# A change to a kernel

A Trainium2 kernel in raw Bass. Each change is traced through the code before it is run; then its result is given, and at the end why.

## The inputs

From the reference program:

~~~python
kernel_name = 'mk_vit_tower_d1_tok_img1024_r4_3a5fec'
~~~

The reference program's inputs, by name, type and shape:

~~~text
x: float32 [32, 3, 96, 96]
L0_tok_W_lin: float32 [256, 768]
L0_tok_b_lin: float32 [256]
L0_tok_class_token: float32 [1, 1, 256]
L0_tok_position_embeddings: float32 [1, 37, 256]
L0_attn_Wq: float32 [256, 256]
L0_attn_Wk: float32 [256, 256]
L0_attn_Wv: float32 [256, 256]
L0_attn_Wc: float32 [256, 256]
L0_ffn_w1: float32 [1024, 256]
L0_ffn_conv_w: float32 [1024, 1, 3]
L0_ffn_conv_b: float32 [1024]
L0_ffn_w2: float32 [256, 1024]
~~~

## The kernel

This version passes the check below. Parts that the changes do not touch are left out, as marked.

~~~python
import concourse.bass as bass
from concourse import mybir
from contextlib import ExitStack
def vit_tower(nc: bass.Bass, x, w_lin, b_lin, cls, pos, wq, wk, wv, wc, w1, conv_w, conv_b, w2, out):
    fp32 = mybir.dt.float32
    fp32r = mybir.dt.float32r
    bf16 = mybir.dt.bfloat16
    ALU = mybir.AluOpType
    ACT = mybir.ActivationFunctionType
    AX = mybir.AxisListType
    P = 128
    B, C, H, W = x.shape
    D, F = w_lin.shape
    HID = w1.shape[0]
    PS = 16
    HP, WP = H // PS, W // PS
    L = HP * WP + 1
    KF = F // P
    KD = D // P
    KH = HID // P
    HB = 16
    NHALF = B // HB
    TI = P // L
    SIZES = [8, 9, 9, 6]
    assert sum(SIZES) == B
    G = len(SIZES)
    FIRST = [sum(SIZES[:g]) for g in range(G)]
    T = [n * L for n in SIZES]
    TILES = [[(i * L, min(TI, n - i) * L) for i in range(0, n, TI)] for n in SIZES]
    NT = [len(tiles) for tiles in TILES]
    DONE = [sum(NT[:g]) for g in range(G + 1)]
    TM, NTM = max(T), max(NT)
    R = TI * L
    EPS_LN, EPS_K, EPS_Q = 1e-5, 1e-6, 1e-5
    ROUND = 1.5 * 2.0 ** 23
    QMAX = 127.0
    BANK = 512
    NPAIR = 4
    BY_POOL = (1, 3)
    def tiles(name, g):
        return [(name + "01", g)] + [(name + "2", g)] * (NT[g] > 2)
    def step_uses(g):
        f, e = g - 1, g - 2
        up, down, nxt = f >= 0, e >= 0, g + 1 < G
        use = [("v", g)] + (tiles("f2_", g - 3) if g >= 3 else []) + [("q", g)]
        use += [("emb01", g + 1)] * (nxt and g > 0) + [("xqT", f)] * up + [("w2T",)] * (g == 1)
        use += [("scale", e)] * down + [("x", 1, k) for k in range(KF)] * (g == 0)
        use += [("emb2", g + 1)] * (nxt and NT[min(g + 1, G - 1)] > 2)
        use += [("w1T",)] * (g == 0) + [("f1", f, i) for i in range(KH // 2 - 1)] * up + tiles("wc", g)
        use += [("f1", f, KH // 2 - 1)] * up + (tiles("f2_", e) if g == G - 1 else [])
        return use + [("hnT", g + 1), ("k", g + 1)] * nxt
    ring = [("lin", 0), ("lin", 1)] + [("x", 0, k) for k in range(KF)]
    ring += tiles("emb", 0) + [("emb01", 1), ("wsum",), ("hnT", 0), ("k", 0)]
    ring += [u for g in range(G) for u in step_uses(g)]
    ring += [("xqT", G - 1)] + [("f1", G - 1, i) for i in range(KH // 2)]
    ring += [("scale", G - 2), ("scale", G - 1)] + tiles("f2_", G - 2) + tiles("f2_", G - 1)
    pair_of = {key: n % NPAIR for n, key in enumerate(ring)}
    before = {key: ring[n - NPAIR] for n, key in enumerate(ring) if n >= NPAIR}
    with ExitStack() as ctx:
        def sb(name, shape, dt=fp32):
            return ctx.enter_context(nc.sbuf_tensor(name, shape, dt))
        def channels(name, k, dt=fp32, at=None, pitch=None):
            flat = sb(name, [P, k * TM], dt)[:, :] if at is None else at.bitcast(dt)
            if pitch:
                return lambda g: flat[:, :k * pitch].rearrange("p (k t) -> p k t", k=k)[:, :, :T[g]]
            return lambda g: flat[:, :k * T[g]].rearrange("p (k t) -> p k t", k=k)
        def sem(name):
            return ctx.enter_context(nc.semaphore(name))
        x_flat = sb("x_flat", [P, C * PS * W])
        x_sb = x_flat[:HB * HP, :].rearrange("p (c m) -> p c m", c=C)
        x_r = sb("x_r", [HB * HP, C, WP, PS * PS])
        lin_sb = sb("lin_sb", [P, KD, F])
        linT = sb("linT", [P, KF, D])
        wq_sb, wk_sb, wv_sb, wc_sb = (sb(n, [P, KD, D]) for n in ("wq_sb", "wk_sb", "wv_sb", "wc_sb"))
        w1q = sb("w1q", [P, KH, D], bf16)
        w2q = sb("w2q", [P, KD, HID], bf16)
        w1T = sb("w1T", [P, KD, KH, P], fp32r)
        w2T = sb("w2T", [P, KH, D], bf16)
        cw_sb = sb("cw_sb", [P, KH, 3])
        cb_sb = sb("cb_sb", [P, KH])
        pos_sb = sb("pos_sb", [R, D])
        add_sb = sb("add_sb", [R, D])
        ident = sb("ident", [P, P])
# ... lines 84 to 127 left out
        even = [t + t % 2 for t in T]
        xq_parts = [sb(name, [P, KD * max(even)], fp32r) for name in ("xq_hi", "xq_lo")]
        hi_padded, lo_padded = (
            lambda g, flat=flat: flat[:, :KD * even[g]].rearrange("p (k t) -> p k t", k=KD) for flat in xq_parts)
        xq_hi, xq_lo = (lambda g, part=part: part(g)[:, :, :T[g]] for part in (hi_padded, lo_padded))
        y_flat = sb("y", [P, KH * TM])
        y = channels("y", KH, fp32, y_flat[:, :], TM)
        act_h = channels("act_h", KH, fp32, x_flat[:, 2 * KD * TM:(2 * KD + KH) * TM], TM)
        hmax = sb("hmax", [P, TM])
        hmax_a = kv_sb(SIZES.index(max(SIZES)))[:, 0, :]
        amax2 = sb("amax2", [R, NTM])
        amc2 = sb("amc2", [R, NTM])
        inv2 = sb("inv2", [R, NTM])
        step2 = sb("step2", [R, 2, NTM])
        s_rep = sb("s_rep", [R, NTM, P])
        s_row = sb("s_row", [P, TM])
        z_flat = sb("z", [P, KH * TM])
        z = channels("z", KH, fp32, z_flat[:, :], TM)
        w1_sb = z_flat[:, :KH * D]
# ... lines 147 to 150 left out
        act_of, z_of, q2_of = ([buf(g) for g in range(G - 1)] + [channels("", KH, dt, at)(G - 1)] for buf, dt, at in (
            (act_h, fp32, last[0]), (z, fp32, last[1]), (q2, bf16, last[2])))
        pairs = [ctx.enter_context(nc.psum_tensor(f"pair{i}", [P, 2, BANK], fp32)) for i in range(NPAIR)]
        def pair(key):
            return pairs[pair_of[key]]
# ... lines 156 to 174 left out
                             "amc1_ok", "inv1_ok", "fac1_ok"))
        qr_ok, xq_ok, hi_ok, lo_ok = (sem(n) for n in ("qr_ok", "xq_ok", "hi_ok", "lo_ok"))
        tap1_ok, tap0_ok, conv_ok, silu_ok, hmax_ok, am2_ok, amc2_ok, inv2_ok, step2_ok, rep_ok, row_ok = (
            sem(n) for n in ("tap1_ok", "tap0_ok", "conv_ok", "silu_ok", "hmax_ok", "am2_ok", "amc2_ok", "inv2_ok",
                             "step2_ok", "rep_ok", "row_ok"))
        z_ok, q2_ok, out_ok, mv_init = sem("z_ok"), sem("q2_ok"), sem("out_ok"), sem("mv_init")
        nm1_ok = sem("nm1_ok")
        xTv_ok = sem("xTv_ok")
        busy_ok = sem("busy_ok")
        tap2_ok, tap2_added, zv_ok, regrouped, gate_ok, hmaxh_ok, down_ok, last_ok = (
            sem(n) for n in (
            "tap2_ok", "tap2_added", "zv_ok", "regrouped", "gate_ok", "hmaxh_ok", "down_ok", "last_ok"))
        def roots1(g):
            return DONE[2] + g - 1
        def emptied(key):
            what, n = key[0], (key[1] if len(key) > 1 else 0)
            two, all_ = DONE[n] + min(2, NT[n]), DONE[n + 1]
            return {
                "lin": (lin_ok, n + 1), "x": (xT_ok, n * KF + key[-1] + 1 if what == "x" else 0),
                "emb01": (h1_ok, two), "emb2": (h1_ok, all_), "hnT": (hnT_ok, n + 1),
                "k": (k_ok, n + 1), "v": (kv_ok, n + 1), "q": (tq_ok, n + 1),
                "wc01": (h2_ok, two), "wc2": (h2_ok, all_), "xqT": (lo_ok, n + 1),
                "wsum": (wmean_d, 1), "w1T": (w1T_ok, 1), "w2T": (w2T_ok, 1),
                "f1": (conv_ok, n * (KH // 2) + key[-1] + 1 if what == "f1" else 0), "scale": (row_ok, n + 1),
                "f2_01": (down_ok, two), "f2_2": (down_ok, all_),
            }[what]
        def by_pool(f, i):
            return i in BY_POOL and (f, i) < (G - 2, 1)
        def own_taps(f, i):
            return 2 * sum(not by_pool(a, b) for a in range(f + 1) for b in range(KH // 2) if (a, b) < (f, i))
        def by_dve(f):
            return KH // 4 if f == G - 1 else 0
# ... lines 207 to 211 left out
        def _(sp):
            def load_x(half):
                for c in range(C):
                    if half >= 1:
                        sp.wait_ge(patches_ok, (half - 1) * C + c + 1)
                    sp.dma_start(x_sb[:, c, :], x_v[c, half * HB:(half + 1) * HB]).then_inc(x_in[half][c], 16)
            sp.dma_start(lin_sb[:, :, :], w_lin.rearrange("(k p) f -> p k f", p=P)).then_inc(lin_in, 16)
            load_x(0)
            for w_sb, w in ((wk_sb, wk), (wv_sb, wv), (wq_sb, wq)):
                sp.dma_start(w_sb[:, :, :], w.rearrange("(k p) e -> p k e", p=P)).then_inc(attn_w_in, 16)
            sp.dma_start(w1_sb[:, :], w1.rearrange("(p j) d -> p (j d)", j=KH)).then_inc(w1_in, 16)
            sp.dma_start(w2_sb[:, :].rearrange("p (k h) -> p k h", k=KD),
                         w2.rearrange("(k p) h -> p k h", p=P)).then_inc(w2_in, 16)
            sp.dma_start(wc_sb[:, :, :], wc.rearrange("(k p) e -> p k e", p=P)).then_inc(wc_in, 16)
            sp.dma_start(cw_sb[:, :, :], conv_w.rearrange("(p j) o k -> p j (o k)", j=KH)).then_inc(conv_in, 16)
            sp.dma_start(cb_sb[:, :], conv_b.rearrange("(p j) -> p j", j=KH)).then_inc(conv_in, 16)
# ... lines 228 to 243 left out
        def _(pool):
# ... lines 245 to 261 left out
            def inv_root_tile(g, j):
                pool.wait_ge(var1_ok, DONE[g] + j + 1)
                nc.gpsimd.tensor_tensor(rstd1[:, j:j + 1], var1[:, j:j + 1], minus_half[:R, j:j + 1],
                                        ALU.pow).then_inc(rstd1_ok, 1)
            def normalise_tile(g, j):
                n = TILES[g][j][1]
                pool.wait_ge(nm1_ok, 1)
                pool.wait_ge(rstd1_ok, DONE[g] + j + 1)
                nc.gpsimd.tensor_scalar(hn[:n, j, :], h1[:n, g % 2, j, :], nmean1[:n, j:j + 1], rstd1[:n, j:j + 1],
                                        ALU.add, ALU.mult).then_inc(hn_ok, 1)
            def inv_root(var, rstd, var_ok, rstd_ok, g):
                pool.wait_ge(var_ok, roots1(g) if var is var1 else g + 1)
                nc.gpsimd.tensor_tensor(rstd[:, :], var[:, :], minus_half[:R, :], ALU.pow).then_inc(rstd_ok, 1)
            def regroup(half):
                for c in range(C):
                    pool.wait_ge(x_in[half][c], 16)
                    pool.wait_ge(x_ps, (half - 1) * KF + (c + 1) * KF // C)
                    nc.gpsimd.tensor_scalar(x_r[:, c, :, :].rearrange("r w (p q) -> r w p q", q=PS),
                                            x_sb[:, c, :].rearrange("r (p w q) -> r w p q", p=PS, q=PS), 1.0, 1.0,
                                            ALU.mult, ALU.mult).then_inc(regrouped, 1)
            def normalise(g):
                if g >= 1:
                    pool.wait_ge(hnT_ps, g)
                pool.wait_ge(rstd1_ok, roots1(g))
                for j, (t0, n) in enumerate(TILES[g]):
                    nc.gpsimd.tensor_scalar(hn[:n, j, :], h1[:n, g % 2, j, :], nmean1[:n, j:j + 1],
                                            rstd1[:n, j:j + 1], ALU.add, ALU.mult).then_inc(hn_ok, 1)
            def centre(g):
                if g >= 1:
                    pool.wait_ge(qr_ok, DONE[g])
                pool.wait_ge(var2_ok, g + 1)
                for j, (t0, n) in enumerate(TILES[g]):
                    nc.gpsimd.tensor_scalar(cen[:n, j, :], h2[:n, g % 3, j, :], nmean2[:n, j:j + 1], 1.0, ALU.add,
                                            ALU.mult).then_inc(cen_ok, 1)
            def gate(g):
                pool.wait_ge(tq_ok, g + 1)
                nc.gpsimd.tensor_scalar(tq(g), tq(g), 1.0, 1.0, ALU.add, ALU.mult).then_inc(gate_ok, 1)
                pool.wait_ge(gate_ok, g + 1)
                pool.wait_ge(kvsum_ok, g + 1)
                if g >= 1:
                    pool.wait_ge(o_ok, g)
                nc.gpsimd.tensor_tensor(mix(g), kvsum(g), tq(g), ALU.mult).then_inc(mix_ok, 1)
            def round_tokens(g):
                if g >= 1:
                    pool.wait_ge(xqT_ps, g)
                pool.wait_ge(fac1_ok, g + 1)
                for j, (t0, n) in enumerate(TILES[g]):
                    pool.wait_ge(qr_ok, DONE[g] + j + 1)
                    nc.gpsimd.tensor_scalar(xq[:n, j, :], qr[:n, j, :], -ROUND, step1[:n, j:j + 1], ALU.add,
                                            ALU.mult).then_inc(xq_ok, 1)
            def add_last_tap(f, i):
                pool.wait_ge(conv_ok, f * (KH // 2) + i + 1)
                yv, uv = (t[:, 2 * i:2 * i + 2, :].rearrange("p k (i l) -> p k i l", l=L)[:, :, :, :L - 1]
                          for t in (y(f), act_of[f]))
                nc.gpsimd.tensor_tensor(yv, yv, uv, ALU.add).then_inc(tap2_added, 1)
            def add_residual(f):
                for j, (t0, n) in enumerate(TILES[f]):
                    pool.wait_ge(down_ok, DONE[f] + j + 1)
                    nc.gpsimd.tensor_tensor(o_sb[:n, f % 2, j, :], o_sb[:n, f % 2, j, :], h2[:n, f % 3, j, :],
                                            ALU.add).then_inc(out_ok, 1)
            def scale_hidden(f):
                pool.wait_ge(row_ok, f + 1)
                for i in range(by_dve(f), KH // 2):
                    if 1 <= f < G - 1:
                        pool.wait_ge(q2_ok, KH // 2 * (f - 1) + i + 1)
                    nc.gpsimd.tensor_tensor(z_of[f][:, 2 * i:2 * i + 2, :], act_of[f][:, 2 * i:2 * i + 2, :],
                                            s_row[:, :T[f]].unsqueeze(1).to_broadcast([P, 2, T[f]]),
                                            ALU.mult).then_inc(z_ok, 1)
            pool.wait_ge(small_ok, 1)
            for j in range(NT[0]):
# ... lines 332 to 364 left out
        def _(pe):
            def take(key):
                if key in before:
                    pe.wait_ge(*emptied(before[key]))
                    if before[key][0] == "x":
                        pe.wait_ge(xTv_ok, before[key][1] * KF + before[key][2] + 1)
                return pair(key)
            def keep_busy(ps, n):
                for _ in range(n):
                    nc.tensor.matmul(ps[:, 1, :2 * P], busy[:, :P], busy[:, :], start=True, stop=True)
# ... lines 375 to 387 left out
            def transpose_x(half):
                for k in range(KF):
                    c, f0 = k // 2, (k % 2) * P
                    ps = take(("x", half, k))
                    if half == 0 and k % 2 == 0:
                        keep_busy(ps, (18, 8, 12)[c])
                    pe.wait_ge(regrouped if half else patches_ok, c + 1)
                    n = HB * HP
                    for wp in range(WP):
                        at = (wp % 3) * n
                        last = nc.tensor.transpose(ps[:, wp // 3, at:at + n], x_r[:, c, wp, f0:f0 + P], ident[:n, :n])
                    last.then_inc(x_ps, 1)
            def embed(g, j):
                t0, n = TILES[g][j]
                ps = take(("emb01" if j == 0 else "emb2", g)) if j != 1 else pair(("emb01", g))
                if g == 0 and j == 0:
                    keep_busy(ps, 4)
                for copied in (xT_ok, xTv_ok):
                    pe.wait_ge(copied, KF * ((FIRST[g] + (t0 + n) // L - 1) // HB + 1))
                for k in range(KF):
                    last = nc.tensor.matmul(ps[:n, j % 2, :D], xT[:, k, FIRST[g] * L + t0:FIRST[g] * L + t0 + n], linT[:, k, :],
                                            start=(k == 0), stop=(k == KF - 1))
                last.then_inc(emb_ps, 1)
            def to_channels(g, key, src, src_ok, signal):
                ps = take((key, g))
                for j, (t0, n) in enumerate(TILES[g]):
                    pe.wait_ge(src_ok, DONE[g] + j + 1)
                    for d in range(KD):
                        last = nc.tensor.transpose(ps[:, d, t0:t0 + n], src[:n, j, d * P:(d + 1) * P], ident[:n, :n])
                last.then_inc(signal, 1)
            def project(g, key, w_sb, signal):
                ps = take((key, g))
                pe.wait_ge(hnT_ok, g + 1)
                for e in range(KD):
                    for d in range(KD):
                        last = nc.tensor.matmul(ps[:, e, :T[g]], w_sb[:, d, e * P:(e + 1) * P], hnT(g)[:, d, :],
                                                start=(d == 0), stop=(d == KD - 1))
                last.then_inc(signal, 1)
            def attn_out(g):
                pe.wait_ge(o_ok, g + 1)
                for j, (t0, n) in enumerate(TILES[g]):
                    if j != 1:
                        ps = take(("wc01" if j == 0 else "wc2", g))
                    for d in range(KD):
                        last = nc.tensor.matmul(ps[:n, j % 2, :D], o_t(g)[:, d, t0:t0 + n], wc_sb[:, d, :],
                                                start=(d == 0), stop=(d == KD - 1))
                    last.then_inc(wc_ps, 1)
            def ffn_up(f, i):
                if i == 0:
                    pe.wait_ge(lo_ok, f + 1)
                    pe.wait_ge(w1T_ok, 1)
                ps = take(("f1", f, i))
                for b in range(2):
                    n = 0
                    for part in (hi_padded, lo_padded):
                        for d in range(KD):
                            last = nc.tensor.matmul(ps[:, b, :even[f]], w1T[:, d, 2 * i + b, :], part(f)[:, d, :],
                                                    start=(n == 0), stop=(n == 2 * KD - 1))
                            n += 1
                last.then_inc(f1_ps, 1)
            def ffn_max(f):
                pe.wait_ge(hmax_ok, f + 1)
                ps = take(("scale", f))
                for j, (t0, n) in enumerate(TILES[f]):
                    last = nc.tensor.transpose(ps[:n, 0, j * P:(j + 1) * P], hmax[:, t0:t0 + n], ident[:, :])
                last.then_inc(max_ps, 1)
            def ffn_row(f):
                pe.wait_ge(rep_ok, f + 1)
                ps = pair(("scale", f))
                for j, (t0, n) in enumerate(TILES[f]):
                    last = nc.tensor.transpose(ps[:, 1, t0:t0 + n], s_rep[:n, j, :], ident[:n, :n])
                last.then_inc(row_ps, 1)
            def down_banks(f):
                ps = take(("f2_01", f))
                return list(zip([ps[:, 0], ps[:, 1]] + ([take(("f2_2", f))[:, 0]] if NT[f] > 2 else []), TILES[f]))
            def down_chunks(f, banks, k0, k1):
                for k in range(k0, k1):
                    pe.wait_ge(q2_ok, KH // 2 * f + k // 2 + 1)
                    for ps, (t0, n) in banks:
                        last = nc.tensor.matmul(ps[:n, :D], q2_of[f][:, k, t0:t0 + n], w2T[:, k, :],
                                                start=(k == 0), stop=(k == KH - 1))
                        if k == KH - 1:
                            last.then_inc(f2_ps, 1)
            def ffn_down(f):
                pe.wait_ge(w2T_ok, 1)
                ps = take(("f2_01", f))
                down_chunks(f, [(ps[:, j], tile) for j, tile in enumerate(TILES[f][:2])], 0, KH)
                if NT[f] > 2:
                    ps = take(("f2_2", f))
                    down_chunks(f, [(ps[:, 0], TILES[f][2])], 0, KH)
            def weight_sum():
                pe.wait_ge(wabs_ok, 2)
                pe.wait_ge(ones_ok, 1)
                ps = take(("wsum",))
                nc.tensor.matmul(ps[:, 0, 0:2], ones[:, :], wabs[:, :], start=True, stop=True).then_inc(wsum_ps, 1)
            def transpose_up_weights():
                pe.wait_ge(identb_ok, 1)
                pe.wait_ge(w1q_ok, 1)
                ps = take(("w1T",))[:, :, :].bitcast(bf16)
                for d in range(KD):
                    for k in range(KH):
                        last = nc.tensor.transpose(ps[:, d, k * P:(k + 1) * P], w1q[:, k, d * P:(d + 1) * P],
                                                   ident_b[:, :])
                last.then_inc(w1T_ps, 1)
            def transpose_down_weights():
                pe.wait_ge(w2q_ok, 1)
                ps = take(("w2T",))[:, :, :].bitcast(bf16)
                w2v = w2q[:, :, :].rearrange("p d (c k) -> p d k c", k=KH)
                for k in range(KH):
                    for d in range(KD):
                        at = (k % 4) * D + d * P
                        last = nc.tensor.transpose(ps[:, k // 4, at:at + P], w2v[:, d, k, :], ident_b[:, :])
                last.then_inc(w2T_ps, 1)
# ... lines 501 to 511 left out
            for g in range(G):
# ... lines 513 to 516 left out
                project(g, "q", wq_sb, q_ps)
                if 0 < g < G - 1:
                    embed(g + 1, 0)
                if f >= 0:
                    to_channels(f, "xqT", xq, xq_ok, xqT_ps)
                if 0 < g < G - 1:
                    embed(g + 1, 1)
                if g == 1:
                    transpose_down_weights()
                if e >= 0:
                    ffn_max(e)
                if g == 0:
                    transpose_x(1)
                if g + 1 < G and NT[g + 1] > 2:
                    embed(g + 1, 2)
                if e >= 0:
                    ffn_row(e)
                if f >= 0:
                    for i in range(KH // 2 - 1):
                        ffn_up(f, i)
                if g == 0:
                    transpose_up_weights()
                    pe.wait_ge(wc_in, 16)
                attn_out(g)
                if f >= 0:
                    ffn_up(f, KH // 2 - 1)
                if g == G - 1:
                    ffn_down(e)
                if g + 1 < G:
                    to_channels(g + 1, "hnT", hn, hn_ok, hnT_ps)
                    project(g + 1, "k", wk_sb, k_ps)
            to_channels(G - 1, "xqT", xq, xq_ok, xqT_ps)
            for i in range(KH // 2):
                ffn_up(G - 1, i)
            ffn_max(G - 2)
# ... lines 552 to 559 left out
        def _(act):
# ... lines 561 to 575 left out
            def collect_x(half):
                for k in range(KF):
                    act.wait_ge(x_ps, half * KF + k + 1)
                    n = HB * HP
                    dst = xT_v[:, k, half * HB:(half + 1) * HB, 1:].rearrange("p b (hp wp) -> p wp b hp", wp=WP)
                    nc.scalar.copy(dst[:, :3], pair(("x", half, k))[:, 0, :3 * n].rearrange(
                        "p (w b h) -> p w b h", w=3, b=HB)).then_inc(xT_ok, 1)
            def evacuate(key, ps_ready, count, dst, done):
                act.wait_ge(ps_ready, count)
                nc.scalar.copy(dst, pair(key)[:, :, :T[key[1]]]).then_inc(done, 1)
            def keys_exp(g):
                act.wait_ge(k_ps, g + 1)
                if g >= 1:
                    act.wait_ge(ksum_ok, g)
                nc.scalar.activation(k_sb(g), pair(("k", g))[:, :, :T[g]], ACT.Exp).then_inc(k_ok, 1)
            def query_tanh(g):
                act.wait_ge(q_ps, g + 1)
                if g >= 1:
                    act.wait_ge(o_ok, g)
                nc.scalar.activation(tq(g), pair(("q", g))[:, :, :T[g]], ACT.Tanh, scale=0.5).then_inc(tq_ok, 1)
            def scale_tokens(g):
                act.wait_ge(fac1_ok, g + 1)
                if g >= 1:
                    act.wait_ge(xq_ok, DONE[g])
                for j, (t0, n) in enumerate(TILES[g]):
                    nc.scalar.activation(qr[:n, j, :], cen[:n, j, :], ACT.Identity, bias=round_sb[:n, :],
                                         scale=fac1[:n, j:j + 1]).then_inc(qr_ok, 1)
            def conv_middle(f, i):
                act.wait_ge(f1_ps, f * (KH // 2) + i + 1)
                if f >= 1:
                    act.wait_ge(silu_ok, (f - 1) * (KH // 2) + i + 1)
                for b in range(2):
                    k = 2 * i + b
                    nc.scalar.activation(y(f)[:, k, :], pair(("f1", f, i))[:, b, :T[f]], ACT.Identity, bias=cb_sb[:, k:k + 1],
                                         scale=cw_sb[:, k, 1:2]).then_inc(tap1_ok, 1)
                if by_pool(f, i):
                    if f >= 1:
                        act.wait_ge(z_ok, (f - 1) * (KH // 2) + i + 1)
                        act.wait_ge(hmax_ok, f)
                    for b in range(2):
                        k = 2 * i + b
                        src = pair(("f1", f, i))[:, b, :T[f]].rearrange("p (i l) -> p i l", l=L)[:, :, 1:]
                        dst = act_of[f][:, k, :].rearrange("p (i l) -> p i l", l=L)[:, :, :L - 1]
                        nc.scalar.activation(dst, src, ACT.Copy, scale=cw_sb[:, k, 2:3]).then_inc(tap2_ok, 1)
            def silu(f, i):
                act.wait_ge(conv_ok, f * (KH // 2) + i + 1)
                if by_pool(f, i):
                    act.wait_ge(tap2_added, f * len(BY_POOL) + BY_POOL.index(i) + 1)
                if 1 <= f < G - 1:
                    act.wait_ge(z_ok, (f - 1) * (KH // 2) + i + 1)
                    act.wait_ge(hmax_ok, f)
                nc.scalar.activation(act_of[f][:, 2 * i:2 * i + 2, :], y(f)[:, 2 * i:2 * i + 2, :],
                                     ACT.Silu).then_inc(silu_ok, 1)
            def scale_down(f):
                act.wait_ge(step2_ok, f + 1)
                for j, (t0, n) in enumerate(TILES[f]):
                    act.wait_ge(f2_ps, DONE[f] + j + 1)
                    if f >= 2:
                        act.wait_ge(stored[f % 2], 32 * sum(NT[f % 2:f:2]))
                    ps = pair(("f2_01" if j < 2 else "f2_2", f))
                    nc.scalar.activation(o_sb[:n, f % 2, j, :], ps[:n, j % 2, :D], ACT.Copy,
                                         scale=step2[:n, f % 2, j:j + 1]).then_inc(down_ok, 1)
            def scale_row(f):
                act.wait_ge(inv2_ok, f + 1)
                nc.scalar.copy(s_rep[:, :, :], inv2[:, :].unsqueeze(2).to_broadcast([R, NTM, P])).then_inc(rep_ok, 1)
                act.wait_ge(row_ps, f + 1)
                if f >= 1:
                    act.wait_ge(z_ok, f * (KH // 2))
                nc.scalar.copy(s_row[:, :T[f]], pair(("scale", f))[:, 1, :T[f]]).then_inc(row_ok, 1)
            def weight_sums():
                magnitudes = h2_all[:, :, :, :].rearrange("p a b d -> p (a b d)")[:, :KH * D]
                for n, (w_sb, w_in) in enumerate(((w1_sb, w1_in), (w2_sb, w2_in))):
                    act.wait_ge(w_in, 16)
                    if n >= 1:
                        act.wait_ge(wabs_ok, n)
                    nc.scalar.activation(magnitudes, w_sb[:, :], ACT.Abs, accum_out=wabs[:, n:n + 1]).then_inc(wabs_ok, 1)
            def collect_hi(g):
                act.wait_ge(xqT_ps, g + 1)
                if g >= 1:
                    act.wait_ge(f1_ps, g * (KH // 2))
                nc.scalar.copy(xq_hi(g), pair(("xqT", g))[:, :, :T[g]]).then_inc(hi_ok, 1)
# ... lines 657 to 659 left out
            def keys(g):
                if g >= 1:
                    act.wait_ge(q_ps, g)
                evacuate(("hnT", g), hnT_ps, g + 1, hnT(g), hnT_ok)
                keys_exp(g)
# ... lines 665 to 667 left out
            nc.scalar.activation(w2_sb[:, :], w2_sb[:, :], ACT.Identity, bias=round_sb[:, :],
                                 scale=wscale[:, 1:2]).then_inc(w2r_d, 1)
            for g in range(G):
                f, e = g - 1, g - 2
# ... lines 672 to 674 left out
                if g == 0:
                    collect_x(1)
                    act.wait_ge(w1T_ps, 1)
                    nc.scalar.copy(w1T[:, :, :, :].rearrange("p d k c -> p d (k c)"),
                                   pair(("w1T",))[:, :, :].bitcast(bf16)).then_inc(w1T_ok, 1)
                if f >= 0:
                    collect_hi(f)
                if g == 1:
                    act.wait_ge(w2T_ps, 1)
                    nc.scalar.copy(w2T[:, :, :].rearrange("p (a b) d -> p a (b d)", a=2),
                                   pair(("w2T",))[:, :, :].bitcast(bf16)).then_inc(w2T_ok, 1)
                if e >= 0:
                    scale_row(e)
                if f >= 0:
                    for i in range(KH // 2):
                        conv_middle(f, i)
                        if g == G - 1 and i >= 1:
                            silu(f, i - 1)
                if g + 1 < G:
                    keys(g + 1)
                    if f >= 0:
                        for i in range(KH // 2):
                            silu(f, i)
                    if e >= 0:
                        scale_down(e)
            scale_tokens(G - 1)
# ... lines 701 to 715 left out
        def _(dve):
            def regroup(c):
                dve.wait_ge(x_in[0][c], 16)
                nc.vector.tensor_copy(x_r[:, c, :, :].rearrange("r w (p q) -> r w p q", q=PS),
                                      x_sb[:, c, :].rearrange("r (p w q) -> r w p q", p=PS, q=PS)).then_inc(
                                          patches_ok, 1)
            def collect_second_bank(half, k0, k1):
                n = HB * HP
                for k in range(k0, k1):
                    dve.wait_ge(x_ps, half * KF + k + 1)
                    dst = xT_v[:, k, half * HB:(half + 1) * HB, 1:].rearrange("p b (hp wp) -> p wp b hp", wp=WP)
                    nc.vector.tensor_copy(dst[:, 3:6], pair(("x", half, k))[:, 1, :3 * n].rearrange(
                        "p (w b h) -> p w b h", w=3, b=HB)).then_inc(xTv_ok, 1)
            def embed_add(g, j):
                    t0, n = TILES[g][j]
                    if g >= 2:
                        dve.wait_ge(h2_ok, DONE[g - 1])
                    dve.wait_ge(emb_ps, DONE[g] + j + 1)
                    ps = pair(("emb01" if j < 2 else "emb2", g))
                    nc.vector.tensor_tensor(h1[:n, g % 2, j, :], ps[:n, j % 2, :D], pos_sb[:n, :], ALU.add).then_inc(h1_ok, 1)
            def moments(g, src, src_ok, st, mvv, nmean, var, st_ok, mv_ok, var_ok):
                for j, (t0, n) in enumerate(TILES[g]):
                    dve.wait_ge(src_ok, DONE[g] + j + 1)
                    nc.vector.bn_stats(st[:n, j, :], src[:n, g % src.shape[1], j, :]).then_inc(st_ok, 1)
                for j, (t0, n) in enumerate(TILES[g]):
                    dve.wait_ge(st_ok, DONE[g] + j + 1)
                    nc.vector.bn_aggr(mvv[:n, j, :], st[:n, j, :]).then_inc(mv_ok, 1)
                dve.wait_ge(mv_ok, DONE[g + 1])
                nc.vector.tensor_scalar(nmean[:, :], mvv[:, :, 0], -1.0, None, ALU.mult)
                nc.vector.tensor_scalar(var[:, :], mvv[:, :, 1], EPS_LN, None, ALU.add).then_inc(var_ok, 1)
            def key_values(g):
                dve.wait_ge(v_ps, g + 1)
                dve.wait_ge(k_ok, g + 1)
                nc.vector.tensor_tensor(kv_sb(g), pair(("v", g))[:, :, :T[g]], k_sb(g), ALU.mult).then_inc(kv_ok, 1)
                first = k_sb(g).rearrange("p d (i l) -> p d i l", l=L)[:, :, :, 0]
                dve.wait_ge(kv_ok, g + 1)
                nc.vector.tensor_scalar(first, first, EPS_K, None, ALU.add).then_inc(keps_ok, 1)
            def running_sums(g):
                dve.wait_ge(start_ok, 1)
                dve.wait_ge(keps_ok, g + 1)
                nc.vector.tensor_tensor_scan(ksum(g).rearrange("p d t -> p (d t)"), image_start[:, :KD * T[g]],
                                             k_sb(g).rearrange("p d t -> p (d t)"), 0.0, ALU.mult,
                                             ALU.add).then_inc(ksum_ok, 1)
                nc.vector.tensor_tensor_scan(kvsum(g).rearrange("p d t -> p (d t)"), image_start[:, :KD * T[g]],
                                             kv_sb(g).rearrange("p d t -> p (d t)"), 0.0, ALU.mult,
                                             ALU.add).then_inc(kvsum_ok, 1)
            def keys_reciprocal(g, d):
                dve.wait_ge(ksum_ok, g + 1)
                nc.vector.reciprocal(krec(g)[:, d, :], ksum(g)[:, d, :]).then_inc(krec_ok, 1)
            def running_mean(g):
                dve.wait_ge(krec_ok, KD * (g + 1))
                dve.wait_ge(mix_ok, g + 1)
                if g >= 1:
                    dve.wait_ge(wc_ps, DONE[g])
                nc.vector.tensor_tensor(o_t(g), mix(g), krec(g), ALU.mult).then_inc(o_ok, 1)
            def residual(g):
                if g >= 3:
                    dve.wait_ge(out_ok, DONE[g - 2])
                for j, (t0, n) in enumerate(TILES[g]):
                    dve.wait_ge(wc_ps, DONE[g] + j + 1)
                    ps = pair(("wc01" if j < 2 else "wc2", g))
                    nc.vector.scalar_tensor_tensor(h2[:n, g % 3, j, :], ps[:n, j % 2, :D], 0.5, h1[:n, g % 2, j, :], ALU.mult,
                                                   ALU.add).then_inc(h2_ok, 1)
            def token_scales(g):
# ... lines 780 to 788 left out
                dve.wait_ge(am1_ok, g + 1)
                nc.vector.tensor_scalar(step1[:, :], amax1[:, :], EPS_Q, 1.0 / QMAX, ALU.max, ALU.mult).then_inc(amc1_ok, 1)
                dve.wait_ge(amc1_ok, g + 1)
                nc.vector.reciprocal(inv1[:, :], step1[:, :]).then_inc(inv1_ok, 1)
                dve.wait_ge(inv1_ok, g + 1)
                nc.vector.tensor_tensor(fac1[:, :], inv1[:, :], rstd2[:, :], ALU.mult)
                nc.vector.tensor_scalar(step1[:, :], step1[:, :], wmean[:R, 0:1], None, ALU.mult).then_inc(fac1_ok, 1)
            def collect_lo(g):
                dve.wait_ge(hi_ok, g + 1)
                nc.vector.tensor_tensor(xq_lo(g), pair(("xqT", g))[:, :, :T[g]], xq_hi(g).bitcast(fp32),
                                        ALU.subtract).then_inc(lo_ok, 1)
            def conv_sides(f, i):
                ps = pair(("f1", f, i))
                yv = y(f).rearrange("p k (i l) -> p k i l", l=L)
                if by_pool(f, i):
                    dve.wait_ge(tap2_ok, 2 * (f * len(BY_POOL) + BY_POOL.index(i) + 1))
                for b in range(2):
                    k, v = 2 * i + b, ps[:, b, :T[f]].rearrange("p (i l) -> p i l", l=L)
# ... lines 807 to 815 left out
                        dve.wait_ge(tap0_ok, done + b + 1)
                        last = nc.vector.scalar_tensor_tensor(yv[:, k, :, :L - 1], v[:, :, 1:], cw_sb[:, k, 2:3],
                                                              yv[:, k, :, :L - 1], ALU.mult, ALU.add)
                last.then_inc(conv_ok, 1)
            def largest(f, k0, k1, to):
                dve.wait_ge(silu_ok, f * (KH // 2) + k1 // 2)
                return nc.vector.tensor_reduce(to, act_of[f][:, k0:k1, :].rearrange("p k t -> p t k"), AX.X, ALU.max,
                                               apply_absolute_value=True)
            def hidden_max(f):
                if f >= 1:
                    dve.wait_ge(max_ps, f)
                largest(f, 0, KH, hmax[:, :T[f]]).then_inc(hmax_ok, 1)
            def hidden_max_first(f):
                largest(f, 0, KH // 2, hmax_a[:, :T[f]]).then_inc(hmaxh_ok, 1)
            def hidden_max_second(f):
                dve.wait_ge(max_ps, f)
                largest(f, KH // 2, KH, hmax[:, :T[f]]).then_inc(hmaxh_ok, 1)
                dve.wait_ge(hmaxh_ok, 2 * (f - G + 3))
                nc.vector.tensor_tensor(hmax[:, :T[f]], hmax[:, :T[f]], hmax_a[:, :T[f]], ALU.max).then_inc(hmax_ok, 1)
            def hidden_scales(f):
                dve.wait_ge(max_ps, f + 1)
                ps = pair(("scale", f))
                for j, (t0, n) in enumerate(TILES[f]):
                    last = nc.vector.tensor_reduce(amax2[:n, j:j + 1], ps[:n, 0, j * P:(j + 1) * P], AX.X, ALU.max)
                last.then_inc(am2_ok, 1)
                dve.wait_ge(am2_ok, f + 1)
                nc.vector.tensor_scalar(amc2[:, :], amax2[:, :], EPS_Q, 1.0 / QMAX, ALU.max, ALU.mult).then_inc(amc2_ok, 1)
                dve.wait_ge(amc2_ok, f + 1)
                nc.vector.reciprocal(inv2[:, :], amc2[:, :]).then_inc(inv2_ok, 1)
                nc.vector.tensor_scalar(step2[:, f % 2, :], amc2[:, :], wmean[:R, 1:2], None, ALU.mult).then_inc(step2_ok, 1)
            def quantise_hidden(f, i0=0, i1=KH // 2):
                for i in range(by_dve(f)):
                    dve.wait_ge(row_ok, f + 1)
                    nc.vector.tensor_tensor(z_of[f][:, 2 * i:2 * i + 2, :], act_of[f][:, 2 * i:2 * i + 2, :],
                                            s_row[:, :T[f]].unsqueeze(1).to_broadcast([P, 2, T[f]]),
                                            ALU.mult).then_inc(zv_ok, 1)
                for i in range(i0, i1):
                    if i < by_dve(f):
                        dve.wait_ge(zv_ok, i + 1)
                    else:
                        dve.wait_ge(z_ok, f * (KH // 2) + i + 1 - by_dve(f))
                    if 1 <= f < G - 1:
                        dve.wait_ge(f2_ps, DONE[f])
                    nc.vector.tensor_scalar(q2_of[f][:, 2 * i:2 * i + 2, :], z_of[f][:, 2 * i:2 * i + 2, :], ROUND, ROUND, ALU.add,
                                            ALU.subtract).then_inc(q2_ok, 1)
            def finish_last():
                f = G - 1
                dve.wait_ge(step2_ok, G)
                for j, (t0, n) in enumerate(TILES[f]):
                    dve.wait_ge(f2_ps, DONE[f] + j + 1)
                    if f >= 2:
                        dve.wait_ge(stored[f % 2], 32 * sum(NT[f % 2:f:2]))
                    ps = pair(("f2_01" if j < 2 else "f2_2", f))
                    nc.vector.scalar_tensor_tensor(o_sb[:n, f % 2, j, :], ps[:n, j % 2, :D], step2[:n, f % 2, j:j + 1],
                                                   h2[:n, f % 3, j, :], ALU.mult, ALU.add).then_inc(last_ok, 1)
            nc.vector.memset(busy[:, :], 1.0).then_inc(busy_ok, 1)
            regroup(0)
# ... lines 873 to 883 left out
            def first_moments(g):
                moments(g, h1, h1_ok, stats, mv, nmean1, var1, st1_ok, mv1_ok, var1_ok)
            def second_moments(g):
                moments(g, h2, h2_ok, stats2, mv2, nmean2, var2, st2_ok, mv2_ok, var2_ok)
            def round_up_weights():
                dve.wait_ge(wscale_ok, 1)
                nc.vector.tensor_scalar(w1_sb[:, :], w1_sb[:, :], wscale[:, 0:1], ROUND, ALU.mult,
                                        ALU.add).then_inc(w1r_d, 1)
                dve.wait_ge(w1r_d, 1)
                nc.vector.tensor_scalar(w1_sb[:, :], w1_sb[:, :], -ROUND, 1.0, ALU.add, ALU.min).then_inc(w1r_d, 1)
            def clip_up_weights():
                dve.wait_ge(w1r_d, 2)
                nc.vector.tensor_scalar(w1q[:, :, :].rearrange("p a b -> p (a b)"), w1_sb[:, :], -1.0, None,
                                        ALU.max).then_inc(w1q_ok, 1)
            def clip_down_weights():
                dve.wait_ge(w2r_d, 1)
                nc.vector.tensor_scalar(w2_sb[:, :], w2_sb[:, :], -ROUND, 1.0, ALU.add, ALU.min).then_inc(w2r_d, 1)
                dve.wait_ge(w2r_d, 2)
                nc.vector.tensor_scalar(w2q[:, :, :].rearrange("p a b -> p (a b)"), w2_sb[:, :], -1.0, None,
                                        ALU.max).then_inc(w2q_ok, 1)
            def tile_moments(g, j):
                n, done = TILES[g][j][1], DONE[g] + j + 1
                embed_add(g, j)
                dve.wait_ge(h1_ok, done)
                nc.vector.bn_stats(stats[:n, j, :], h1[:n, g % 2, j, :]).then_inc(st1_ok, 1)
                dve.wait_ge(st1_ok, done)
                nc.vector.bn_aggr(mv[:n, j, :], stats[:n, j, :]).then_inc(mv1_ok, 1)
                dve.wait_ge(mv1_ok, done)
                nc.vector.tensor_scalar(var1[:, j:j + 1], mv[:, j, 1:2], EPS_LN, None, ALU.add).then_inc(var1_ok, 1)
            def tile_normalise(g, j):
                n = TILES[g][j][1]
                if g >= 1:
                    dve.wait_ge(hnT_ps, g)
                dve.wait_ge(rstd1_ok, DONE[g] + j + 1)
                nc.vector.tensor_scalar(hn[:n, j, :], h1[:n, g % 2, j, :], mv[:n, j, 0:1], rstd1[:n, j:j + 1],
                                        ALU.subtract, ALU.mult).then_inc(hn_ok, 1)
# ... lines 920 to 924 left out
            nc.vector.tensor_scalar(wmean[:, :], pair(("wsum",))[:, 0, 0:2], 1.0 / (HID * D), 1e-5, ALU.mult,
                                    ALU.max).then_inc(wmean_d, 1)
            dve.wait_ge(wmean_d, 1)
            nc.vector.reciprocal(wscale[:, :], wmean[:, :]).then_inc(wscale_ok, 1)
# ... lines 929 to 933 left out
            for g in range(G):
                f, e = g - 1, g - 2
                if f >= 0:
                    token_scales(f)
                key_values(g)
                running_sums(g)
                if g == 0:
                    collect_second_bank(1, 0, KF)
                    clip_up_weights()
                if e >= 0:
                    hidden_max(e)
                keys_reciprocal(g, 0)
                if 0 < g < G - 1:
                    embed_add(g + 1, 0)
                if e >= 0:
                    hidden_scales(e)
                if f >= 0:
                    collect_lo(f)
                keys_reciprocal(g, 1)
                if 0 < g < G - 1:
                    embed_add(g + 1, 1)
                running_mean(g)
                if 0 < g < G - 1 and NT[g + 1] > 2:
                    embed_add(g + 1, 2)
                if 0 < g < G - 1:
                    first_moments(g + 1)
                if g == 0:
                    tile_moments(1, 2)
                    nc.vector.tensor_scalar(nmean1[:, 2:3], mv[:, 2, 0:1], -1.0, None, ALU.mult).then_inc(nm1_ok, 1)
                    clip_down_weights()
# ... lines 964 to 996 left out
_INS = ['x', 'L0_tok_W_lin', 'L0_tok_b_lin', 'L0_tok_class_token', 'L0_tok_position_embeddings', 'L0_attn_Wq',
        'L0_attn_Wk', 'L0_attn_Wv', 'L0_attn_Wc', 'L0_ffn_w1', 'L0_ffn_conv_w', 'L0_ffn_conv_b', 'L0_ffn_w2']
_OUTS = [((32, 37, 256), 'float32')]
def kernel(**inputs):
# ... lines 1001 to 1006 left out
    for name in _INS:
        a = _np.ascontiguousarray(inputs[name])
        arrays[f"in_{name}_dram"] = a
        args.append(nc.dram_tensor(f"in_{name}_dram", a.shape, _mybir.dt.from_np(a.dtype), kind="ExternalInput").ap())
    for i, (shape, dtype) in enumerate(_OUTS):
        dt = _mybir.dt.from_np(_np.dtype(dtype))
        args.append(nc.dram_tensor(f"out_{i}_dram", shape, dt, kind="ExternalOutput").ap())
# ... lines 1014 to 1018 left out
~~~

## The check

Each version is built for the chip and then run in the instruction-level simulator with its race detector on. The run must end, and the outputs must be finite and agree with the reference within bounds. A version can fail by a data race, a semaphore race, a deadlock, NaN or inf, wrong values, a read of memory that it has not written, or a refusal by the build. The simulator fills memory that was never written with NaN and refuses most reads of bytes that still belong to an earlier tile.

## Change 1, to the kernel above

~~~diff
--- before.py
+++ after.py
@@ -71,6 +71,8 @@
         x_r = sb("x_r", [HB * HP, C, WP, PS * PS])
         lin_sb = sb("lin_sb", [P, KD, F])
         linT = sb("linT", [P, KF, D])
+        lin_flat = lin_sb[:, :, :].rearrange("p d f -> p (d f)")
+        tap2 = [lin_flat[:, n * 2 * TM:(n + 1) * 2 * TM].rearrange("p (b t) -> p b t", b=2) for n in range(len(BY_POOL))]
         wq_sb, wk_sb, wv_sb, wc_sb = (sb(n, [P, KD, D]) for n in ("wq_sb", "wk_sb", "wv_sb", "wc_sb"))
         w1q = sb("w1q", [P, KH, D], bf16)
         w2q = sb("w2q", [P, KD, HID], bf16)
@@ -134,6 +136,7 @@
         y = channels("y", KH, fp32, y_flat[:, :], TM)
         act_h = channels("act_h", KH, fp32, x_flat[:, 2 * KD * TM:(2 * KD + KH) * TM], TM)
         hmax = sb("hmax", [P, TM])
+        hpair = sb("hpair", [P, 2, TM])
         hmax_a = kv_sb(SIZES.index(max(SIZES)))[:, 0, :]
         amax2 = sb("amax2", [R, NTM])
         amc2 = sb("amc2", [R, NTM])
@@ -181,9 +184,9 @@
         nm1_ok = sem("nm1_ok")
         xTv_ok = sem("xTv_ok")
         busy_ok = sem("busy_ok")
-        tap2_ok, tap2_added, zv_ok, regrouped, gate_ok, hmaxh_ok, down_ok, last_ok = (
+        tap2_ok, tap2_added, zv_ok, regrouped, gate_ok, hmaxh_ok, hpair_ok, abs_ok, down_ok, last_ok = (
             sem(n) for n in (
-            "tap2_ok", "tap2_added", "zv_ok", "regrouped", "gate_ok", "hmaxh_ok", "down_ok", "last_ok"))
+            "tap2_ok", "tap2_added", "zv_ok", "regrouped", "gate_ok", "hmaxh_ok", "hpair_ok", "abs_ok", "down_ok", "last_ok"))
         def roots1(g):
             return DONE[2] + g - 1
         def emptied(key):
@@ -311,8 +314,8 @@
                                             ALU.mult).then_inc(xq_ok, 1)
             def add_last_tap(f, i):
                 pool.wait_ge(conv_ok, f * (KH // 2) + i + 1)
-                yv, uv = (t[:, 2 * i:2 * i + 2, :].rearrange("p k (i l) -> p k i l", l=L)[:, :, :, :L - 1]
-                          for t in (y(f), act_of[f]))
+                yv, uv = (t.rearrange("p k (i l) -> p k i l", l=L)[:, :, :, :L - 1]
+                          for t in (y(f)[:, 2 * i:2 * i + 2, :], tap2[BY_POOL.index(i)][:, :, :T[f]]))
                 nc.gpsimd.tensor_tensor(yv, yv, uv, ALU.add).then_inc(tap2_added, 1)
             def add_residual(f):
                 for j, (t0, n) in enumerate(TILES[f]):
@@ -610,12 +613,11 @@
                                          scale=cw_sb[:, k, 1:2]).then_inc(tap1_ok, 1)
                 if by_pool(f, i):
                     if f >= 1:
-                        act.wait_ge(z_ok, (f - 1) * (KH // 2) + i + 1)
-                        act.wait_ge(hmax_ok, f)
+                        act.wait_ge(tap2_added, (f - 1) * len(BY_POOL) + BY_POOL.index(i) + 1)
                     for b in range(2):
                         k = 2 * i + b
                         src = pair(("f1", f, i))[:, b, :T[f]].rearrange("p (i l) -> p i l", l=L)[:, :, 1:]
-                        dst = act_of[f][:, k, :].rearrange("p (i l) -> p i l", l=L)[:, :, :L - 1]
+                        dst = tap2[BY_POOL.index(i)][:, b, :T[f]].rearrange("p (i l) -> p i l", l=L)[:, :, :L - 1]
                         nc.scalar.activation(dst, src, ACT.Copy, scale=cw_sb[:, k, 2:3]).then_inc(tap2_ok, 1)
             def silu(f, i):
                 act.wait_ge(conv_ok, f * (KH // 2) + i + 1)
@@ -626,6 +628,13 @@
                     act.wait_ge(hmax_ok, f)
                 nc.scalar.activation(act_of[f][:, 2 * i:2 * i + 2, :], y(f)[:, 2 * i:2 * i + 2, :],
                                      ACT.Silu).then_inc(silu_ok, 1)
+            def magnitudes(f):
+                for i in range(KH // 2):
+                    act.wait_ge(silu_ok, f * (KH // 2) + i + 1)
+                    if f >= 1:
+                        act.wait_ge(q2_ok, KH // 2 * (f - 1) + i + 1)
+                    nc.scalar.activation(z_of[f][:, 2 * i:2 * i + 2, :], act_of[f][:, 2 * i:2 * i + 2, :],
+                                         ACT.Abs).then_inc(abs_ok, 1)
             def scale_down(f):
                 act.wait_ge(step2_ok, f + 1)
                 for j, (t0, n) in enumerate(TILES[f]):
@@ -684,10 +693,12 @@
                     nc.scalar.copy(w2T[:, :, :].rearrange("p (a b) d -> p a (b d)", a=2),
                                    pair(("w2T",))[:, :, :].bitcast(bf16)).then_inc(w2T_ok, 1)
                 if e >= 0:
-                    scale_row(e)
+                    magnitudes(e)
                 if f >= 0:
                     for i in range(KH // 2):
                         conv_middle(f, i)
+                        if e >= 0 and i == 0:
+                            scale_row(e)
                         if g == G - 1 and i >= 1:
                             silu(f, i - 1)
                 if g + 1 < G:
@@ -822,9 +833,20 @@
                 return nc.vector.tensor_reduce(to, act_of[f][:, k0:k1, :].rearrange("p k t -> p t k"), AX.X, ALU.max,
                                                apply_absolute_value=True)
             def hidden_max(f):
+                m = hpair[:, :, :T[f]]
+                for i in range(1, KH // 2):
+                    if i == 1 and f >= 1:
+                        dve.wait_ge(hmax_ok, f)
+                    dve.wait_ge(abs_ok, f * (KH // 2) + i + 1)
+                    if i > 1:
+                        dve.wait_ge(hpair_ok, f * (KH // 2 - 1) + i - 1)
+                    nc.vector.tensor_tensor(m, z_of[f][:, 0:2, :] if i == 1 else m, z_of[f][:, 2 * i:2 * i + 2, :],
+                                            ALU.max).then_inc(hpair_ok, 1)
                 if f >= 1:
                     dve.wait_ge(max_ps, f)
-                largest(f, 0, KH, hmax[:, :T[f]]).then_inc(hmax_ok, 1)
+                dve.wait_ge(hpair_ok, (f + 1) * (KH // 2 - 1))
+                nc.vector.tensor_tensor(hmax[:, :T[f]], hpair[:, 0, :T[f]], hpair[:, 1, :T[f]],
+                                        ALU.max).then_inc(hmax_ok, 1)
             def hidden_max_first(f):
                 largest(f, 0, KH // 2, hmax_a[:, :T[f]]).then_inc(hmaxh_ok, 1)
             def hidden_max_second(f):
@@ -940,16 +962,16 @@
                 if g == 0:
                     collect_second_bank(1, 0, KF)
                     clip_up_weights()
-                if e >= 0:
-                    hidden_max(e)
                 keys_reciprocal(g, 0)
                 if 0 < g < G - 1:
                     embed_add(g + 1, 0)
+                if f >= 0:
+                    collect_lo(f)
+                if e >= 0:
+                    hidden_max(e)
+                keys_reciprocal(g, 1)
                 if e >= 0:
                     hidden_scales(e)
-                if f >= 0:
-                    collect_lo(f)
-                keys_reciprocal(g, 1)
                 if 0 < g < G - 1:
                     embed_add(g + 1, 1)
                 running_mean(g)
~~~

### Trace

1. The diff, in order.
- `lin_flat`, `tap2`: two [P, 2, TM] fp32 views over `lin_sb`.
- `hpair`: new [P, 2, TM] fp32 SBUF tensor.
- New semaphores `hpair_ok`, `abs_ok`.
- `add_last_tap`: second operand moves from `act_of[f]` to `tap2`.
- `conv_middle`: the third-tap product goes to `tap2`; the waits on `z_ok` and `hmax_ok` become one on `tap2_added`.
- New ACT `magnitudes(f)`: |act| into `z_of[f]`, `abs_ok` +1 per pair.
- ACT loop: `magnitudes(e)` takes the place of `scale_row(e)`, which moves behind `conv_middle(f, 0)`.
- DVE `hidden_max`: pairwise maxima from `z_of` through `hpair` to `hmax`.
- DVE loop: `collect_lo(f)` moves ahead of `hidden_max(e)`; `hidden_scales(e)` moves after `keys_reciprocal(g, 1)`.

2. Constants. The output has 37 rows per image, so L = 37, TI = 3, T = [296, 333, 333, 222], NT = [3, 3, 3, 2], DONE = [0, 3, 6, 9, 11], TM = 333. D = 256 gives KD = 2. `transpose_down_weights` uses `k // 4` over two banks, consistent with KH = 8 and four f1 pairs per group. F = 3·256 = 768.

3. Do the `tap2` views fit? `lin_sb` has 2·768 = 1536 floats per partition. View 0 covers 0..665 and view 1 covers 666..1331. They fit and are disjoint. The only printed users of `lin_sb` are its load and the PE transposes, whose body is left out. The first `tap2` write is in `conv_middle(0, 1)` behind `f1_ps` ≥ 2. `linT` is used for embedding long before that matmul, and the Trainium skill page "TensorE: Matmul & The Clock Gate" states that matmuls complete in program order, so the PE's reads of `lin_sb` are over. Whether an omitted line aliases `lin_sb` is not visible.

4. Is `tap2` reuse ordered? `by_pool(f, i)` holds for (0,1), (0,3), (1,1), (1,3); (2,1) is not below (2,1). `tap2_added` counts 1, 2 for f = 0 and 3, 4 for f = 1. `conv_middle(1, 1)` waits for 0·2+0+1 = 1, and `conv_middle(1, 3)` for 2. These are exactly the reads of views 0 and 1. The reader waits for `conv_ok`, which follows `tap2_ok` ≥ 2·(f·2+index+1) on the DVE. Columns `:L - 1` are written and the same columns are read. All operands are fp32 SBUF on Pool, so they are legal. Closed.

5. Did `act_of` lose protection with the two dropped waits? Its remaining ACT writer is `silu`, which still waits for `z_ok` and `hmax_ok` when `1 <= f < G - 1`. `magnitudes(0)` reads the tensor before that, and its results reach `hmax_ok` through `abs_ok`. Closed.

6. Is `z_of` safe as scratch? `magnitudes(0)` overwrites `w1_sb`, last read by `clip_up_weights`; `w1q_ok` → `w1T_ps` → the ACT copy at g = 0 closes that. `magnitudes(1)` waits for `q2_ok` ≥ i+1, the read of `z_of[0]` block i, and the TM pitch keeps block i at the same bytes. Pool's `scale_hidden` later overwrites the magnitudes, but only after `row_ok`, which follows `rep_ok`, `inv2_ok`, `am2_ok`, `max_ps` and `hmax_ok`. Closed.

7. `hidden_max` counts. For f = 0: i = 1, 2, 3 wait for `abs_ok` ≥ 2, 3, 4; i = 2, 3 wait for `hpair_ok` ≥ 1, 2; the final maximum waits for 3. For f = 1: `abs_ok` ≥ 6, 7, 8, `hpair_ok` ≥ 4, 5, then 6, and the first `hpair` write waits for `hmax_ok` ≥ 1. All agree. `hidden_max` runs in the loop for e = 0 and 1, and `magnitudes(e)` likewise. The final groups appear to use the first/second forms, but their calls are left out.

8. Can the moved `scale_row` be reached? It is the only printed place that increments `rep_ok`: `nc.scalar.copy(s_rep[:, :, :], ...).then_inc(rep_ok, 1)`. At g = 2, f = 1 and e = 0. The ACT stream is now:
- `collect_hi(1)`;
- `magnitudes(0)`: `silu_ok` ≥ 1..4, all issued at g = 1, so it passes;
- `conv_middle(1, 0)`: `act.wait_ge(f1_ps, f * (KH // 2) + i + 1)`, which is 1·4+0+1 = 5;
- only then `scale_row(0)`.

9. Who brings `f1_ps` to 5? `ffn_up(0, 0..3)` at g = 1 adds four. The fifth comes from `ffn_up(1, 0)`. The PE body is not in the diff, and at g = 2 it is, from `project` q on: `project` q, `embed(3, 0)`, `to_channels(1, "xqT", ...)`, `embed(3, 1)`, `ffn_max(0)`, no third embed since NT[3] = 2, then `if e >= 0: ffn_row(e)`, and only after it `for i in range(KH // 2 - 1): ffn_up(f, i)`.

10. What does `ffn_row(0)` need? Its first line is `pe.wait_ge(rep_ok, f + 1)`, that is `rep_ok` ≥ 1. No `scale_row` ran earlier, because e was negative at g = 0 and g = 1. So `rep_ok` is 0, and its increment stands in the ACT stream behind the wait for `f1_ps` ≥ 5.

11. Could an engine overtake its own wait? The PE's reorder window only pulls weight loads ahead of matmuls in flight. The matmuls keep program order and cannot pass the sequencer's wait. ACT is strict FIFO according to "PSUM — Partial Sum Buffer". No printed line gives another source for either semaphore. The ring agrees with the PE order: `("scale", e)` stands before `("f1", f, i)` in `step_uses`. The cycle is ACT waits for `f1_ps` = 5 → PE `ffn_up(1, 0)` → PE `ffn_row(0)` → `rep_ok` = 1 → ACT `scale_row(0)`. It holds on every schedule.

12. Does something else stop first? The DVE at g = 2 does `collect_lo(1)` on `hi_ok` ≥ 2, available from ACT before `magnitudes`. It then runs `hidden_max(0)`, `keys_reciprocal` and `hidden_scales(0)` on `max_ps` ≥ 1, which the PE provides in `ffn_max(0)`. These go through, so the `inv2_ok` that `scale_row` waits for first is reached while ACT never gets to it. The local name `magnitudes` in `weight_sums` is assigned within that function and does not clash. `hpair` adds 2664 bytes per partition; the total cannot be formed from the printed lines.

13. Weighing. The data accesses up to g = 2 have closing waits: `tap2` by `tap2_added`, `z_of` by `q2_ok` and `abs_ok`, `hpair` by `hpair_ok` and `hmax_ok`. The moved `scale_row(e)` forms a certain circular wait between ACT and PE at g = 2, independent of timing. The forecast is that the run stops there, with PE held on `rep_ok` and ACT on `f1_ps`. The remaining risk to this forecast is an omitted line that changes one of the two counts, and nothing printed suggests one.

Verdict before the run: it deadlocks (chance of passing: 3 in 100).

### Result

The version deadlocked.

~~~text
DeadlockException: Deadlock detected!
simulate(): machine quiescent with 20 timeline(s) still parked — deadlock:
  core 0 I-1256: parked on SemWait { wait: SyncWait { sync_type: semaphore, id: 148, ant_name: Some("f1_ps"), wait_mode: sem_ge_imm, wait_value: Some(5), wait_reg: None }, receive_overhead_ns: 4 }
  core 0 I-1763: parked on SemWait { wait: SyncWait { sync_type: semaphore, id: 185, ant_name: Some("tap1_ok"), wait_mode: sem_ge_imm, wait_value: Some(9), wait_reg: None }, receive_overhead_ns: 7 }
  core 0 I-207: parked on SemWait { wait: SyncWait { sync_type: semaphore, id: 195, ant_name: Some("row_ok"), wait_mode: sem_ge_imm, wait_value: Some(1), wait_reg: None }, receive_overhead_ns: 35 }
[cut]
~~~

## Why change 1 failed

Another version passed the same check. Against the failing version:

~~~diff
--- before.py
+++ after.py
@@ -44,10 +44,10 @@
         up, down, nxt = f >= 0, e >= 0, g + 1 < G
         use = [("v", g)] + (tiles("f2_", g - 3) if g >= 3 else []) + [("q", g)]
         use += [("emb01", g + 1)] * (nxt and g > 0) + [("xqT", f)] * up + [("w2T",)] * (g == 1)
-        use += [("scale", e)] * down + [("x", 1, k) for k in range(KF)] * (g == 0)
+        use += [("f1", f, 0)] * up + [("scale", e)] * down + [("x", 1, k) for k in range(KF)] * (g == 0)
         use += [("emb2", g + 1)] * (nxt and NT[min(g + 1, G - 1)] > 2)
-        use += [("w1T",)] * (g == 0) + [("f1", f, i) for i in range(KH // 2 - 1)] * up + tiles("wc", g)
-        use += [("f1", f, KH // 2 - 1)] * up + (tiles("f2_", e) if g == G - 1 else [])
+        use += [("w1T",)] * (g == 0) + [("f1", f, 1)] * up + tiles("wc", g)
+        use += [("f1", f, i) for i in range(2, KH // 2)] * up + (tiles("f2_", e) if g == G - 1 else [])
         return use + [("hnT", g + 1), ("k", g + 1)] * nxt
     ring = [("lin", 0), ("lin", 1)] + [("x", 0, k) for k in range(KF)]
     ring += tiles("emb", 0) + [("emb01", 1), ("wsum",), ("hnT", 0), ("k", 0)]
@@ -526,6 +526,8 @@
                     embed(g + 1, 1)
                 if g == 1:
                     transpose_down_weights()
+                if f >= 0:
+                    ffn_up(f, 0)
                 if e >= 0:
                     ffn_max(e)
                 if g == 0:
@@ -535,14 +537,14 @@
                 if e >= 0:
                     ffn_row(e)
                 if f >= 0:
-                    for i in range(KH // 2 - 1):
-                        ffn_up(f, i)
+                    ffn_up(f, 1)
                 if g == 0:
                     transpose_up_weights()
                     pe.wait_ge(wc_in, 16)
                 attn_out(g)
                 if f >= 0:
-                    ffn_up(f, KH // 2 - 1)
+                    for i in range(2, KH // 2):
+                        ffn_up(f, i)
                 if g == G - 1:
                     ffn_down(e)
                 if g + 1 < G:
@@ -967,13 +969,13 @@
                     embed_add(g + 1, 0)
                 if f >= 0:
                     collect_lo(f)
+                if 0 < g < G - 1:
+                    embed_add(g + 1, 1)
                 if e >= 0:
                     hidden_max(e)
                 keys_reciprocal(g, 1)
                 if e >= 0:
                     hidden_scales(e)
-                if 0 < g < G - 1:
-                    embed_add(g + 1, 1)
                 running_mean(g)
                 if 0 < g < G - 1 and NT[g + 1] > 2:
                     embed_add(g + 1, 2)
~~~

At g = 2, f = 1 and e = 0, change 1 moves `scale_row(e)` behind `conv_middle(f, 0)` on ACT. `conv_middle(1, 0)` first executes `act.wait_ge(f1_ps, f * (KH // 2) + i + 1)`, value 5, the first wait printed in the message. Group 0 gives only four increments; the fifth is `ffn_up(1, 0)`. PE issues that after `ffn_row(0)`, whose `pe.wait_ge(rep_ok, f + 1)` needs 1. Only `scale_row(0)` supplies it, behind ACT's wait. PE's parked wait is likely in the cut part. `row_ok` 1 fits Pool's `scale_hidden(0)`, and `tap1_ok` 9 the first tap of `conv_middle(1, 0)`; both are downstream.

In the passing kernel before change 1, `scale_row(e)` stood ahead of `conv_middle`, so PE's same order was harmless.

The repair issues `ffn_up(f, 0)` before `ffn_max(e)` and `ffn_row(e)`, drops it from the later loop, and puts `("f1", f, 0)` before `("scale", e)` in the ring so that PSUM pairs follow the new order. Its pair predecessor is then `("v", 2)`, emptied by `kv_ok` without `row_ok`. This cures the cycle.

The rule comes from the code: each stream's wait precedes the increment the other needs. A chip would hang too: the Trainium skill's "Debugging Trainium Hangs" names unsatisfiable semaphore waits as a cause (not run).

The trace in hindsight. The forecast was right. Steps 8 to 10 decided it: ACT needs `f1_ps` 4 + 1 = 5, while PE needs `rep_ok` 1 before `ffn_up(1, 0)`. The message confirms the ACT wait at 5, and its `tap1_ok` 9 and `row_ok` 1 fit step 12, where the DVE passes `hidden_scales(0)` while `scale_row(0)` is never reached. It does not print the PE wait on `rep_ok`, so that half stays derived from the code. Step 3 left a possible alias of `lin_sb` open; the deadlock alone does not settle it, but the passing version's diff leaves `tap2` untouched, so the simulator found no fault there.

To carry over. When a producer is moved behind another wait on its engine, follow that wait to the engine that satisfies it and check whether that engine first waits for the moved producer. If the cure reorders PSUM users, check that the `ring` list follows the new issue order.
